# A change to a kernel

A Trainium2 kernel in raw Bass. Each change is traced through the code before it is run; then its result is given, and at the end why.

## The inputs

From the reference program:

~~~python
kernel_name = 'mk_cond_resid_d4_seqx_r2_8e56ab'
~~~

The reference program's inputs, by name, type and shape:

~~~text
x: float32 [2, 2048, 512]
cond_1024: float32 [2, 512]
L0_cond_W1: float32 [512, 512]
L0_cond_b1: float32 [512]
L0_cond_W2: float32 [512, 512]
L0_cond_b2: float32 [512]
L1_cond_Wx: float32 [512, 512]
L1_cond_Wh: float32 [512, 512]
L1_cond_b: float32 [512]
L2_cond_W_router: float32 [8, 1024]
L2_cond_router_bias: float32 [8]
L2_cond_s_w1: float32 [2, 1024, 512]
L2_cond_s_w3: float32 [2, 1024, 512]
L2_cond_s_w2: float32 [2, 512, 1024]
L2_cond_r_w1: float32 [8, 512, 512]
L2_cond_r_w2: float32 [8, 512, 512]
L3_cond_W: float32 [512, 1024]
L3_cond_b: float32 [512]
L3_cond_alpha: float32 [512]
~~~

## The kernel

This version passes the check below. Parts that the changes do not touch are left out, as marked.

~~~python
from contextlib import ExitStack
import numpy as np
import concourse.bass as bass
from concourse import mybir
ALU = mybir.AluOpType
ACT = mybir.ActivationFunctionType
AX = mybir.AxisListType
F32 = mybir.dt.float32
F32R = mybir.dt.float32r
F16 = mybir.dt.float16
I32 = mybir.dt.int32
P = 128
BATCH, TIME, D = 2, 2048, 512
KD = D // P
SEGS = 32
STEPS = TIME // SEGS
LANES = SEGS * BATCH
TOKENS = BATCH * TIME
CHUNK_STEPS = 4
CW = CHUNK_STEPS * LANES
CHUNKS = TOKENS // CW
TOL = 2.0 ** -19
EXPERTS = 8
GW = 512
# ... lines 25 to 29 left out
def scan_layer(nc, name, src, x_in, x_out, cond, ident, ones, warm, rough, leaky, parts, gate=None, ready=None):
    WARM, ROUGH = warm // CHUNK_STEPS, rough // CHUNK_STEPS
    PK = KD // parts
    own = [slice(h * PK, (h + 1) * PK) for h in range(parts)]
    SKIP = CHUNKS - WARM
    assert WARM >= 4
    CHECK_LINKS, MARKS = 4, 4
    with ExitStack() as ctx:
        sb = lambda n, s, d=F32: ctx.enter_context(nc.sbuf_tensor(f"{name}_{n}", s, d))
        sems = []
        def sem(n):
            sems.append(nc.alloc_semaphore(name=f"{name}_{n}"))
            return sems[-1]
        psum = lambda n, s: ctx.enter_context(nc.psum_tensor(f"{name}_{n}", s, F32))
        if gate:
            xs = sb("xs", [P, CHUNKS, KD, CW])
            x_hi = [sb(f"x_hi{i}", [P, KD, CW], F32R) for i in range(2)]
# ... lines 47 to 49 left out
            wraw = sb("wraw", [P, 2, KD, D])
            wr_hi, wr_lo = sb("wr_hi", [P, KD, D], F16), sb("wr_lo", [P, KD, D], F16)
            wx_hi, wx_lo = sb("wx_hi", [P, KD, D], F32R), sb("wx_lo", [P, KD, D], F32R)
            bias = sb("bias", [P, KD])
            scale, inv_scale = sb("scale", [P, 1]), sb("inv_scale", [P, 1])
        else:
            xs, x_hi, x_lo, hist, xo = (ready[n] for n in ("xs", "x_hi", "x_lo", "hist", "xo"))
            wr_hi, wr_lo, wx_hi, wx_lo, b2, inv_scale, decay = (ready[n] for n in ("wr_hi", "wr_lo", "wx_hi", "wx_lo", "b2", "inv_scale", "decay"))
        mx = sb("mx", [P, 4])
        h_hi = sb("h_hi", [P, KD, LANES + BATCH], F16) if gate else ready["h_hi"]
        h_lo = sb("h_lo", [P, KD, LANES + BATCH], F16)
        e_prev, e_diff = sb("e_prev", [P, KD, LANES - BATCH]), sb("e_diff", [P, KD, LANES - BATCH])
        running = sb("running", [1, 1], I32)
        acc = [psum(f"acc{i}", [P, KD, CW]) for i in range(2)]
        pm = psum("pm", [P, 512]) if gate else ready["pm"]
        if leaky:
            hd, ones16, x_scale = ready["hd"], ready["ones16"], ready["x_scale"]
            gt, gz, arg = sb("gt", [P, KD, LANES]), sb("gz", [P, KD, LANES]), sb("arg", [P, KD, LANES])
        if gate:
            w1, w2 = sb("w1", [P, KD, D]), sb("w2", [P, KD, D])
            wrt, b12 = sb("wrt", [P, KD, EXPERTS]), sb("b12", [P, 2, KD])
            pre, sig, hid = (sb(n, [P, KD, BATCH]) for n in ("pre", "sig", "hid"))
            gate2 = sb("gate2", [P, KD, BATCH])
            pg = [psum(f"pg{i}", [P, 512]) for i in range(3)]
# ... lines 74 to 85 stand in the diff
        x_loaded = [sem(f"x_loaded{i}") for i in range(CHUNKS // 2)] if gate else ready["x_loaded"]
        zeroed, w_chain, w_mm = sem("zeroed"), sem("w_chain"), sem("w_mm")
        wr_hi_ready, wx_hi_ready, wr_ready, wx_ready = sem("wr_hi_ready"), sem("wx_hi_ready"), sem("wr_ready"), sem("wx_ready")
        b_ready, bias_set, marked, h0_ready = sem("b_ready"), sem("bias_set"), sem("marked"), sem("h0_ready")
        x_hi_ready, x_ready, bulk_done = sem("x_hi_ready"), sem("x_ready"), sem("bulk_done")
        pre_ready, g_ready, gz_ready, arg_ready = sem("pre_ready"), sem("g_ready"), sem("gz_ready"), sem("arg_ready")
        hi_ready, lo_ready, h32_ready, hd_ready = sem("hi_ready"), sem("lo_ready"), sem("h32_ready"), sem("hd_ready")
# ... lines 93 to 141 left out
        is_end = lambda c, o: o is not None and isinstance(c, int) and c == CHUNKS - 1
        xs_chunk = lambda c: xs[:, bass.ds(c, 1)].rearrange("p o k n -> p (o k) n")
        quarter = lambda c, j: xs[:, bass.ds(c, 1), j, :].rearrange("p o n -> p (o n)")
        with nc.Block(no_gpsimd_drain=True) as block:
            @block.sync
            def _(sp):
                for s in (hi_ready, lo_ready, h32_ready):
                    sp.sem_inc(s, parts)
                sp.sem_inc(hd_ready, parts)
                for s in stored:
                    sp.sem_inc(s, 16)
                sp.sem_inc(summed, 2)
                if gate:
# ... lines 155 to 160 stand in the diff
                    sp.dma_start(b12[:, 1, :], gate["b2"]).then_inc(small_in, 16)
                    sp.dma_start(wrt[:], gate["router_t"]).then_inc(small_in, 16)
                    sp.dma_start(gate["wrx"][:], gate["router_x"]).then_inc(small_in, 16)
                    sp.dma_start(sel[:], gate["sel"]).then_inc(small_in, 16)
                    sp.dma_start(w2[:], gate["w2"]).then_inc(w2_in, 16)
                    sp.dma_start(bias[:], src["b"]).then_inc(b_in, 16)
                    sp.dma_start(wraw[:, 1], src["wx"]).then_inc(wx_in, 16)
                else:
                    ready["last_store"](sp)
                for i in range(CHUNKS // 2):
                    c = (SKIP - SKIP % 2 + 2 * i) % CHUNKS
# ... lines 172 to 179 stand in the diff
                    sp.wait_ge(summed, o + 3)
                    sp.dma_start(x_out[bass.ds(c, 1)].rearrange("o p k n -> p (o k) n"), xo[p]).then_inc(stored[p], 16)
                    if summing[0] and not isinstance(c, int):
                        wait_alone(sp, summed_up, c, 1)
                        sp.dma_start(raw[p], gate["norms"][bass.ds(c + 1, 1)].rearrange("o p r n -> p (o r) n")).then_inc(raw_in[p], 16)
                def full_round(r):
                    summing[0] = gate is not None and isinstance(r, int)
                    full_chunks(sp, r, store)
                    if summing[0]:
                        for i in range(2):
                            sp.wait_ge(raw_in[i], 16 * (1 + (CHUNKS - 4) // 2))
                    if leaky or not isinstance(r, int):
                        for p in range(2):
                            wait_alone(sp, stored[p], r * (CHUNKS // 2) * 16 + 16, 16)
                over_rounds(sp, lambda: None, full_round)
            @block.gpsimd
            def _(pool):
                nc.gpsimd.memset(h_lo[:], 0.0).then_inc(zeroed, 1)
                if gate:
# ... lines 199 to 211 stand in the diff
                    for again in range(MARKS):
                        for i in range(2):
                            for m in range(KD):
                                mm = nc.tensor.matmul(acc[i][:, m, :], zeros[:, 0:P], zeros[:, 0:CW], start=(m % 2 == 0), stop=(m % 2 == 1), skip_group_check=True)
                    mm.then_inc(marked, 1)
# ... lines 217 to 228 stand in the diff
                    nc.tensor.matmul(pm[:, P:P + 1], ones[0:1, :], mx[0:1, 3:4], start=True, stop=True).then_inc(w_mm, 1)
                    pe.wait_ge(small_in, 80)
                    for k in range(KD):
                        mm = nc.tensor.matmul(pg[2][0:BATCH, 0:EXPERTS], cond[:, k, :], wrt[:, k, :], start=(k == 0), stop=(k == KD - 1))
                    mm.then_inc(lt_mm, 1)
                    pe.wait_ge(w2_in, 16)
                    pe.wait_ge(hid_done, 1)
                    gate_rows(hid, w2)
                    pe.wait_ge(row_out, 2)
                    gate_turns()
                    pe.wait_ge(lt_out, 1)
                    nc.tensor.matmul(pg[2][:, EXPERTS:2 * EXPERTS], sel[:], lt2[:], start=True, stop=True).then_inc(lt_mm, 1)
                def bulk(q, p, m, rough):
                    if m == 0:
                        if first_fine(q):
                            pe.wait_ge(wx_ready, 1)
                        if rough:
                            pe.wait_ge(x_hi_ready, q * KD + KD)
# ... lines 247 to 251 left out
                    for k in range(KD):
                        if first_fine(q) and m == 0:
                            pe.wait_ge(x_ready, k + 1)
                        for w, x in (((wx_hi, x_hi),) if rough else ((wx_hi, x_hi), (wx_lo, x_hi), (wx_hi, x_lo))):
                            mm = nc.tensor.matmul(acc[p][:, m, :], w[:, k, cols], x[p][:, k, :],
                                                  start=(not gate and m % 2 == 0 and k == 0 and x is x_hi and w is wx_hi), stop=False, skip_group_check=True)
                    if not gate:
                        mm = nc.tensor.matmul(acc[p][:, m, :], b2[:, cols], ones16, start=False, stop=False, skip_group_check=True)
                    if m == KD - 1:
                        mm.then_inc(bulk_done, 1)
                def chunk(q, p, c, o, u, ahead):
                    rough = rough_chunk(q)
                    for j in range(CHUNK_STEPS):
# ... lines 265 to 267 left out
                        def state(ms, ks, w, h, last=False):
                            for m in range(*ms.indices(KD)):
                                for k in range(*ks.indices(KD)):
                                    mm = nc.tensor.matmul(out[m], w[:, k, m * P:(m + 1) * P], h[:, k, at:at + LANES], start=False,
# ... lines 272 to 276 left out
                        if leaky:
# ... lines 278 to 288 left out
                            state(a, b, wr_hi, h_lo, True).then_inc(pre_ready, 1)
                            state(b, b, wr_hi, h_hi)
                            state(b, b, wr_lo, h_hi)
                            state(b, b, wr_hi, h_lo, True).then_inc(pre_ready, 1)
                        for h in range(0 if leaky else parts):
                            pe.wait_ge(hi_ready, s * parts + h + 1)
                            if not leaky and not rough:
                                pe.wait_ge(h32_ready, (s - ROUGH * CHUNK_STEPS) * parts + h + 1)
# ... lines 297 to 301 left out
                            else:
                                for part in own:
                                    state(part, own[h], wr_hi, h_hi, True).then_inc(pre_ready, 1)
                        if not rough and not leaky:
                            for h in range(parts):
                                pe.wait_ge(lo_ready, (s - ROUGH * CHUNK_STEPS) * parts + h + 1)
                                if h < parts - 1:
                                    state(every, own[h], wr_hi, h_lo)
                                else:
                                    for part in own:
                                        state(part, own[h], wr_hi, h_lo, True).then_inc(pre_ready, 1)
                        if not is_end(c, o):
                            bulk(q + 1, 1 - p, j, rough_chunk(q + 1))
                        if summing[0] and isinstance(c, int) and (c, j) == (14, 0):
                            pe.wait_ge(s_chain, 5)
                            nc.tensor.matmul(pm[0:4, P:2 * P], mxs[:, 0:4], ident[:], start=True, stop=True).then_inc(s_hop, 1)
                        if summing[0] and isinstance(c, int) and (c, j) == (14, 2):
                            pe.wait_ge(s_chain, 7)
# ... lines 320 to 330 stand in the diff
                    summing[0] = gate is not None and isinstance(r, int)
                    if not isinstance(r, int):
                        for m in range(KD):
                            bulk((r - 1) * CHUNKS + WARM, 0, m, False)
                    full_chunks(pe, r, chunk)
                    if gate:
                        idle_products(nc, pg[0][:], wr_hi[:, 0, 0:P], wr_hi[:, 1, :], 7)
                    pe.wait_ge(check, (r - 1) * CHECK_LINKS + 2)
                    nc.tensor.matmul(pm[0:1, 0:P], mx[:, 0:1], ident[:], start=True, stop=True).then_inc(check_row, 1)
                    if gate:
                        idle_products(nc, pg[0][:], wr_hi[:, 0, 0:P], wr_hi[:, 1, :], 4)
                over_rounds(pe, warm_round, full_round)
            @block.scalar
            def _(act):
                def set_bias(p, bank):
                    pair = slice(2 * bank, 2 * bank + 2)
                    nc.scalar.activation(acc[p][:, pair, :], bias[:, pair].unsqueeze(2).broadcast_to([P, 2, CW]), ACT.Copy).then_inc(bias_set, 1)
                def all_read(q, s):
                    act.wait_ge(hi_ready, (s + 1) * parts)
# ... lines 350 to 380 stand in the diff
                    if leaky:
                        nc.scalar.activation(x_hi[p][:, j, :], quarter(c, j), ACT.Copy, scale=x_scale[:, 0:1]).then_inc(x_hi_ready, 1)
                    else:
                        nc.scalar.copy(x_hi[p][:, j, :], quarter(c, j)).then_inc(x_hi_ready, 1)
                def chunk(q, p, c, o, u, ahead):
                    for j in range(CHUNK_STEPS):
                        s = q * CHUNK_STEPS + j
                        cols = slice(j * LANES, (j + 1) * LANES)
                        for h, part in enumerate(own):
                            act.wait_ge(pre_ready, s * parts + h + 1)
                            if leaky:
                                nc.scalar.activation(gt[:, part], acc[p][:, part, cols], ACT.Sigmoid, scale=inv_scale[:, 0:1]).then_inc(g_ready, 1)
                        if j == 0 and o is not None:
                            act.wait_ge(summed, o + 1)
                        for h, part in enumerate(own):
# ... lines 396 to 400 left out
                            nc.scalar.activation(h_hi[:, part, BATCH:], pre_act, ACT.Tanh, scale=in_scale).then_inc(hi_ready, 1)
                            if not rough_chunk(q):
                                nc.scalar.activation(hist[p][:, part, cols], pre_act, ACT.Tanh, scale=in_scale).then_inc(h32_ready, 1)
                        if gate and j == 0 and not (isinstance(q, int) and q == 0):
                            all_read(q, s)
                            set_bias(1 - p, 1)
                        if gate and j == CHUNK_STEPS - 1:
                            all_read(q, s + 1)
                            set_bias(p, 0)
                        if ahead is not None:
                            if j == 0:
                                act.wait_ge(bulk_done, q + 1)
# ... lines 413 to 421 stand in the diff
                        q0 = (r - 1) * CHUNKS + WARM
                        wait_alone(act, bulk_done, q0, WARM)
                        for i in range(2):
                            for k in range(KD):
                                split(q0 + i, i, i, k)
                    full_chunks(act, r, chunk)
                over_rounds(act, warm_round, full_round)
            @block.vector
            def _(dve):
                done = [0]
                def link(ins):
                    done[0] += 1
                    ins.then_inc(w_chain, 1)
                    dve.wait_ge(w_chain, done[0])
                def gate_bias(layer):
                    dve.wait_ge(g_mm, layer + 1)
# ... lines 438 to 445 stand in the diff
                    if rough_chunk(q):
                        return
                    dve.wait_ge(x_hi_ready, q * KD + j + 1)
                    if leaky:
                        nc.vector.scalar_tensor_tensor(x_lo[p][:, j, :], quarter(c, j), x_scale[:, 0:1], x_hi[p][:, j, :], ALU.mult, ALU.subtract).then_inc(x_ready, 1)
                    else:
                        nc.vector.tensor_tensor(x_lo[p][:, j, :], quarter(c, j), x_hi[p][:, j, :].bitcast(F32), ALU.subtract).then_inc(x_ready, 1)
# ... lines 453 to 485 left out
                if gate:
                    dve.wait_ge(wr_in, 16)
                    link(nc.vector.tensor_reduce(mx[:, 2:3], wraw[:, 0], AX.XY, ALU.max, apply_absolute_value=True))
# ... lines 489 to 493 left out
                    nc.vector.tensor_tensor(hid[:], pre[:], sig[:], ALU.mult).then_inc(hid_done, 1)
                    dve.wait_ge(w_mm, 2)
                    link(nc.vector.tensor_scalar(mx[:, 0:1], pm[:, P:P + 1], 2.0 ** -80, 2.0 ** 100, ALU.max, ALU.min))
                    link(nc.vector.tensor_single_scalar(mx[:, 1:2].bitcast(I32), mx[:, 0:1].bitcast(I32), 0x7F800000, ALU.bitwise_and))
                    link(nc.vector.tensor_scalar(inv_scale[:], mx[:, 1:2], 2.0 ** -13, None, ALU.mult))
                    link(nc.vector.tensor_scalar(scale[:].bitcast(I32), mx[:, 1:2].bitcast(I32), -1.0, float((254 + 13) << 23), ALU.mult, ALU.add))
                    dve.wait_ge(b_in, 16)
                    nc.vector.tensor_scalar(bias[:], bias[:], scale[:, 0:1], None, ALU.mult).then_inc(b_ready, 1)
# ... lines 502 to 508 stand in the diff
                dve.wait_ge(zeroed, 2 if gate else 1)
                if gate:
                    link(nc.vector.tensor_copy(h_hi[:, :, 0:BATCH], cond[:]))
                nc.vector.tensor_tensor(h_lo[:, :, 0:BATCH], cond[:], h_hi[:, :, 0:BATCH], ALU.subtract).then_inc(h0_ready, 1)
                if gate:
                    dve.wait_ge(hid_done, 1)
                    gate_bias(1)
# ... lines 516 to 521 stand in the diff
                    dve.wait_ge(check_row, r)
                    tied(nc.vector.tensor_reduce(mx[0:1, 3:4], pm[0:1, 0:P], AX.X, ALU.max))
                    tied(nc.vector.tensor_scalar(running[:], mx[0:1, 3:4], TOL, None, ALU.is_gt))
                def largest(c, j):
                    nc.vector.tensor_reduce(xmax[:, bass.ds(c, 1), j:j + 1].rearrange("p o j -> p (o j)"), quarter(c, j), AX.X, ALU.max,
                                            apply_absolute_value=True)
                def chunk(q, p, c, o, u, ahead):
                    for j in range(CHUNK_STEPS):
                        s = q * CHUNK_STEPS + j
# ... lines 531 to 533 left out
                        fine = s - ROUGH * CHUNK_STEPS
# ... lines 535 to 546 left out
                        if not rough:
                            for h, part in enumerate(own):
                                dve.wait_ge(h32_ready, (fine + 1) * parts + h + 1)
                                dve.wait_ge(hi_ready, (s + 1) * parts + h + 1)
                                nc.vector.tensor_tensor(h_lo[:, part, BATCH:], hist[p][:, part, cols], h_hi[:, part, BATCH:], ALU.subtract).then_inc(lo_ready, 1)
                                if leaky:
                                    nc.vector.tensor_tensor(hd[:, part, BATCH:], hist[p][:, part, cols],
                                                            decay[:, part].unsqueeze(2).broadcast_to([P, KD // parts, LANES]), ALU.mult).then_inc(hd_ready, 1)
# ... lines 555 to 564 left out
                        if gate and o is None and (q, j) == (1, 0):
                            nc.vector.scalar_tensor_tensor(wr_lo[:], wraw[:, 0], scale[:, 0:1], wr_hi[:], ALU.mult, ALU.subtract).then_inc(wr_ready, 1)
# ... lines 567 to 583 left out
                        if gate and o is None:
                            if q == 0:
                                scale_x((SKIP + 3) % CHUNKS, j)
                            else:
                                for i in range(((q - 1) * CHUNK_STEPS + j) * 3, ((q - 1) * CHUNK_STEPS + j) * 3 + 3):
                                    scale_x((SKIP + 4 + i // KD) % CHUNKS, i % KD)
# ... lines 590 to 592 left out
                    ins.then_inc(check, 1)
                    dve.wait_ge(check, (turn[0] - 1) * CHECK_LINKS + turn[1])
                def warm_round():
                    if gate:
                        for k in range(KD):
                            low(0, WARM % 2, SKIP, k)
                        assert (WARM - 1) * CHUNK_STEPS * 3 == (CHUNKS - 4) * KD
# ... lines 600 to 609 stand in the diff
                    warm_chunks(chunk)
                    nc.vector.tensor_copy(e_prev[:], hist[1][:, :, CW - LANES:CW - BATCH])
                def full_round(r):
                    summing[0] = gate is not None and isinstance(r, int)
                    if summing[0]:
                        dve.wait_ge(x_scaled, CHUNKS * KD)
                    if not isinstance(r, int):
                        for i in range(2):
                            for k in range(KD):
                                low((r - 1) * CHUNKS + WARM + i, i, i, k)
                    turn[:] = [r, 0]
                    full_chunks(dve, r, chunk)
                    nc.vector.tensor_copy(e_prev[:], hist[1][:, :, CW - LANES:CW - BATCH])
# ... lines 623 to 626 left out
HID = 16
PIECE = KD * P
TILE = 3 * PIECE
MATRIX = KD * D
# ... lines 631 to 633 left out
SLOT_TILES = (2 * TOKENS + EXPERTS * (P - 1)) // P
SLOTS = SLOT_TILES * P
TILES = TOKENS // P
# ... lines 637 to 642 left out
ROUGH_CHUNK, ROUGH_STEPS, ROUGH_AT = 2, 28, 35
# ... lines 644 to 648 left out
ROWS_RING = 4
# ... lines 650 to 653 left out
def row_ring(keep, t):
    half = t % ROWS_RING
    return keep[("xh", "xl")[half // 2]][0][:, half % 2].rearrange("p k n -> p (k n)")
def next_scan(nc, keep, base):
# ... lines 658 to 663 left out
    xs = put("xs", [P, CHUNKS, KD, CW], F32, CHUNKS * KD * CW)
    x_hi, x_lo, hist, xo = lane("x_hi", F16), lane("x_lo", F16), lane("hist", F32), [t[:] for t in lane("xo", F32)]
# ... lines 666 to 668 left out
    wr_hi, wr_lo = (put(n, [P, KD, D], F16, MATRIX) for n in ("wr_hi", "wr_lo"))
    wx_hi, wx_lo = (put(n, [P, KD, D], F16, MATRIX) for n in ("wx_hi", "wx_lo"))
# ... lines 671 to 685 left out
def shared_part(nc, src, part, keep, x_in, x_out, dram):
    first_part = part == 0
    arena, ident = keep["arena"], keep["ident"]
# ... lines 689 to 696 left out
    with ExitStack() as ctx:
        sb = lambda n, s, d=F32: ctx.enter_context(nc.sbuf_tensor(f"sh{part}_{n}", s, d))
        sem = lambda n: ctx.enter_context(nc.semaphore(f"sh{part}_{n}"))
        psum = lambda n, s: ctx.enter_context(nc.psum_tensor(f"sh{part}_{n}", s, F32))
        stage, xres, xh, xl = (keep[n] for n in ("stage", "xres", "xh", "xl"))
        sig = [sb(f"sig{i}", [P, GW]) for i in range(2)]
# ... lines 703 to 705 left out
        h_lo = [sb(f"h_lo{i}", [P, GW], F16) for i in range(2)]
# ... lines 707 to 719 left out
        x_loaded = [sem("x_loaded0"), sem("x_loaded1")]
# ... lines 721 to 728 left out
        if first_part:
# ... lines 730 to 733 left out
            s, sel, eq, key, one1, one2, both, g = (scratch(TILES * EXPERTS, "p (t e) -> p t e", e=EXPERTS) for _ in range(8))
            top, den, ok, rec = (scratch(TILES) for _ in range(4))
            consts = at[0]
            lanes, token = scratch(P), scratch(TILES)
# ... lines 738 to 760 left out
            la_in, la_hi_ready, la_lo_ready, row_turned, xt_stored, wr_hi_ready, wr_ready, logits_out = (
                sem(n) for n in ("la_in", "la_hi_ready", "la_lo_ready", "row_turned", "xt_stored", "wr_hi_ready", "wr_ready", "logits_out"))
            wrx, wr_both = keep["wrx"], keep["wr_both"]
            wr_hi, wr_lo = wr_both[:, :, 0:EXPERTS], wr_both[:, :, EXPERTS:2 * EXPERTS]
            logits_hi = sem("logits_hi")
            const_in, zeroed, list_ready, list_used, listed = sem("const_in"), sem("zeroed"), sem("list_ready"), sem("list_used"), sem("listed")
        else:
# ... lines 768 to 772 left out
            scan, cond = keep["scan"], keep["cond"]
            brow, b_lo, b2, decay, lk_scale, lk_inv, lk_mx = (keep[n] for n in ("brow", "b_lo", "b2", "decay", "lk_scale", "lk_inv", "lk_mx"))
            lk_px, lk_wx, lk_diag = (keep[n] for n in ("lk_px", "lk_wx", "lk_diag"))
            wr_raw, wx_raw = (stage[q % 2][:].rearrange("p (k n) -> p k n", k=KD) for q in (LOADED, LOADED + 1))
            b_in, b_zeroed, wr_hi_ready, wx_hi_ready, b_lo_ready, split_done = (sem(n) for n in ("b_in", "b_zeroed", "wr_hi_ready", "wx_hi_ready", "b_lo_ready", "split_done"))
# ... lines 778 to 822 left out
        with nc.Block(no_gpsimd_drain=True) as block:
            @block.sync
            def _(sp):
# ... lines 826 to 832 left out
                def load_x(gl):
# ... lines 834 to 836 left out
                    sp.dma_start(xres[slot(gl)][:], x_in[c:c + 2].rearrange("c p k n -> p c k n")).then_inc(x_loaded[slot(gl)], 16)
# ... lines 838 to 848 left out
                def load_look(a):
# ... lines 850 to 854 left out
                    sp.dma_start(la, x_in[2 * a:2 * a + 2].rearrange("c p k n -> p c k n")).then_inc(la_in, 16)
# ... lines 856 to 875 left out
                def load_pair(v):
                    c, half = ROUGH_CHUNK + v // 2, v % 2
# ... lines 878 to 882 left out
                    sp.dma_start(scan["z"][v % 2], x_out[c][:, :, half * 2 * LANES:(half + 1) * 2 * LANES]).then_inc(z_in[v % 2], 16)
# ... lines 884 to 952 left out
            def _(pe):
                def first(n):
# ... lines 955 to 960 left out
                    for half in range(2):
# ... lines 962 to 967 left out
                        for k in range(KD):
# ... lines 969 to 971 left out
                            for w, x in ((hi, xh), (hi + TILE, xh), (hi, xl)):
                                mm = nc.tensor.matmul(p1[u % P1][:], arena[:, w:w + P], x[slot(gl)][:, :, k, :], start=(j == 0), stop=(j == 3 * KD - 1))
                                j += 1
                        mm.then_inc(p1_filled, 1)
                def second(n):
# ... lines 977 to 983 left out
                    for m in range(KD):
                        hi = w0 + m * P
                        for j, (w, h) in enumerate(((hi, h_hi), (hi + TILE, h_hi), (hi, h_lo))):
                            mm = nc.tensor.matmul(p2[m][:], arena[:, w:w + P], h[n % 2][:], start=(i == 0 and j == 0), stop=(i == HID - 1 and j == 2))
                    mm.then_inc(h_used, 1)
                def logits(a):
# ... lines 990 to 994 left out
                    for t in range(GROUP_TILES):
                        for k in range(KD):
                            for x, w in ((la_hi, 2 * EXPERTS), (la_lo, EXPERTS)):
                                mm = nc.tensor.matmul(px[:, 2 * t * EXPERTS:2 * t * EXPERTS + w], x[:, k, t * P:(t + 1) * P], wr_both[:, k, 0:w],
                                                      start=(k == 0 and x is la_hi), stop=(k == KD - 1 and x is la_lo))
                    mm.then_inc(px_filled, 1)
                def spread_max(links, w, turn):
                    pe.wait_ge(chain, links + 2 * turn)
                    if turn == 0:
                        mm = nc.tensor.matmul(px[0:w, 0:P], mxs[:, 0:w], ident[:], start=True, stop=True)
                    else:
                        mm = nc.tensor.matmul(px[:, P:P + w], full[0:w, :], diag[0:w, 0:w], start=True, stop=True)
                    mm.then_inc(hop, 1)
                def rough_step(s):
# ... lines 1009 to 1019 left out
                            nc.tensor.matmul(acc[:, m, :], scan["wx_hi"][:, k, cols], scan["x16"][s // 2 % 2][:, k, s % 2 * LANES:(s % 2 + 1) * LANES],
                                             start=(m == 0 and k == 0), stop=False, skip_group_check=True)
                    for m in range(KD):
                        nc.tensor.matmul(acc[:, m, :], b2[:, m * P:(m + 1) * P], scan["ones16"][:, 0:LANES], start=False, stop=False, skip_group_check=True)
                    for m in range(KD):
                        for k in range(KD):
                            mm = nc.tensor.matmul(acc[:, m, :], scan["wr_hi"][:, k, m * P:(m + 1) * P], scan["h_hi"][:, k, BATCH:], start=False,
# ... lines 1027 to 1031 left out
                for n in range(ITEMS):
# ... lines 1033 to 1042 left out
                        nc.tensor.matmul(px[:, P:P + 2], keep["ones"][0:2, :], lk_diag[0:2, 0:2], start=True, stop=True).then_inc(hop, 1)
                    if first_part and n == ROUTE_AT + 2:
                        pe.wait_ge(chain, CHOSEN)
                        for h in range(2):
                            mm = nc.tensor.matmul(px[:, h * P:(h + 1) * P], both[:, h * 16:(h + 1) * 16, :].rearrange("p t e -> p (t e)"), full, start=True, stop=True)
# ... lines 1048 to 1054 left out
                    if first_part and 0 <= u < LISTS:
                        pe.wait_ge(list_ready, u + 1)
                        for i in range(LISTED):
                            mm = nc.tensor.matmul(px[:, 0:SLOT_TILES], at_lane[u % 2][:, i, :], in_tile[u % 2][:, i, 0:SLOT_TILES],
# ... lines 1059 to 1180 left out
            def _(dve):
# ... lines 1182 to 1378 left out
                def scan_scale(step):
# ... lines 1380 to 1419 left out
                    elif step == 6:
                        dve.wait_ge(wr_hi_ready, 1)
# ... lines 1422 to 1424 left out
                        nc.vector.tensor_copy(scan["h_hi"][:, :, 0:BATCH], cond[:]).then_inc(rough_room, 1)
                    elif step == 7:
                        nc.vector.tensor_tensor(scan["hd"][:, :, 0:BATCH], cond[:], decay[:].unsqueeze(2).broadcast_to([P, KD, BATCH]), ALU.mult).then_inc(hd_ready, 1)
# ... lines 1428 to 1441 left out
                if first_part:
# ... lines 1443 to 1448 left out
                    dve.wait_ge(wr_hi_ready, 1)
                    nc.vector.scalar_tensor_tensor(wr_lo, wrx[:], scl[:, 3:4], wr_hi, ALU.mult, ALU.subtract).then_inc(wr_ready, 1)
# ... lines 1451 to 1453 left out
                for n in range(ITEMS):
# ... lines 1455 to 1457 left out
                    nc.vector.scalar_tensor_tensor(half_h[n % 2][:], sig[n % 2][:], 2.0 ** -41, p1[2 * n % P1][:], ALU.mult, ALU.mult).then_inc(p1_free, 1)
# ... lines 1459 to 1464 left out
                    nc.vector.tensor_tensor(h_lo[n % 2][:], full_h[n % 2][:], h_hi[n % 2][:], ALU.subtract).then_inc(h_ready, 1)
# ... lines 1466 to 1494 left out
                    else:
# ... lines 1496 to 1501 left out
                        v, half = divmod(n - (ROUGH_AT - 2), 2)
# ... lines 1503 to 1516 left out
            def _(pool):
                if first_part:
                    token_of = keep["token_of"]
                    nc.clear_and_free_semaphores(keep["spent"])
                    nc.gpsimd.memset(full, 1.0).then_inc(zeroed, 1)
# ... lines 1522 to 1527 left out
                else:
                    nc.gpsimd.memset(b2[:], 0.0).then_inc(b_zeroed, 1)
# ... lines 1530 to 1555 left out
def routed_part(nc, src, keep, x_in, x_out, dram):
# ... lines 1557 to 1563 left out
    with ExitStack() as ctx:
        sb = lambda n, s, d=F32: ctx.enter_context(nc.sbuf_tensor(f"ro_{n}", s, d))
        sem = lambda n: ctx.enter_context(nc.semaphore(f"ro_{n}"))
        psum = lambda n, s, d=F32: ctx.enter_context(nc.psum_tensor(f"ro_{n}", s, d))
# ... lines 1568 to 1573 left out
        pf, py = [psum(f"pf{i}", [P, D]) for i in range(2)], [psum(f"py{i}", [P, D]) for i in range(2)]
        rows_in = keep["rows_in"]
        stage_in, x_loaded, xh_ready, xl_ready = sem("stage_in"), sem("x_loaded"), sem("xh_ready"), sem("xl_ready")
# ... lines 1577 to 1579 left out
        with nc.Block(no_gpsimd_drain=True) as block:
# ... lines 1581 to 1587 left out
            def _(sp):
# ... lines 1589 to 1603 left out
                for t in range(SLOT_TILES):
# ... lines 1605 to 1611 left out
                    if t in LEAD_AT:
                        q = LEAD_AT.index(t)
                        sp.dma_start(keep["stage"][q][:, 0:TILE], src["shared_w"][q + 1]).then_inc(stage_in, 16)
                    if t == X_AT + 2:
# ... lines 1616 to 1618 left out
                        sp.dma_start(xres[:], x_in[c:c + 2].rearrange("c p k n -> p c k n")).then_inc(x_loaded, 16)
# ... lines 1620 to 1623 left out
            def _(pe):
                def product(out, a, e, w0):
                    i = 0
                    for k in range(KD):
                        for lhs, w in ((0, 0), (0, MATRIX), (D, 0)):
                            mm = nc.tensor.matmul(out, a[:, lhs + k * P:lhs + (k + 1) * P],
# ... lines 1630 to 1633 left out
                def first(t, e):
# ... lines 1635 to 1652 left out
            def _(act):
                def leave(t):
# ... lines 1655 to 1657 left out
                    nc.scalar.activation(y[t % 2], py[t % 2][:], ACT.Copy, scale=2.0 ** -12).then_inc(y_ready, 1)
                for t in range(SLOT_TILES):
# ... lines 1660 to 1662 left out
                    nc.scalar.activation(h[t % 2], pf[t % 2][:], ACT.Gelu, scale=fac[:, 2:3]).then_inc(g_done, 1)
# ... lines 1664 to 1666 left out
                    nc.scalar.activation(hs[t % 2][:, 0:D], h[t % 2], ACT.Copy, scale=fac[:, 3:4]).then_inc(hh_ready, 1)
                    if t >= LAG:
                        leave(t - LAG)
                    if SPLIT_AT <= t < SPLIT_AT + KD:
                        act.wait_ge(x_loaded, 16)
                        nc.scalar.activation(xh[:, :, t - SPLIT_AT, :], xres[:, :, t - SPLIT_AT, :], ACT.Copy, scale=scl[:, 0:1]).then_inc(xh_ready, 1)
# ... lines 1673 to 1675 left out
            def _(dve):
                add_shared(nc, keep, 0, (PART_GROUPS - 1) % 2)
                for t in range(SLOT_TILES):
                    dve.wait_ge(hh_ready, t + 1)
                    nc.vector.scalar_tensor_tensor(hs[t % 2][:, D:2 * D], h[t % 2], fac[:, 3:4], hs[t % 2][:, 0:D], ALU.mult, ALU.subtract).then_inc(hs_ready, 1)
# ... lines 1681 to 1685 left out
def build(nc, src, out, x2, x3, dram):
    with ExitStack() as ctx:
        sb = lambda n, s, d=F32: ctx.enter_context(nc.sbuf_tensor(n, s, d))
        ident, ones, ident16 = sb("ident", [P, P]), sb("ones", [4, P]), sb("ident16", [P, P], F16)
        cond, lt, wrx = sb("cond", [P, KD, BATCH]), sb("lt", [P, EXPERTS]), sb("wrx", [P, KD, EXPERTS])
        sums = sb("sums", [P, NORMS_S + NORMS_R, KD])
# ... lines 1692 to 1698 stand in the diff
        sem = lambda n: ctx.enter_context(nc.semaphore(n))
        pair = lambda n, d: [sm(f"{n}{i}", [P, 2, KD, CW], d) for i in range(2)]
        base = nc.sbuf_base
        keep = {**kept, "spent": spent, "x2_stored": x2_stored, "cond": cond, "ident": ident, "ones": ones, "arena": sm("arena", [P, ARENA], F16),
                "xres": [xres0, sm("xres1", [P, 2, KD, CW])], "xh": pair("xh", F16), "xl": pair("xl", F16),
                "wr_both": sm("router_both", [P, KD, 2 * EXPERTS], F16), "gsel": sm("gsel", [P, 2, TILES]), "slots": sm("slots", [P, 2, TILES], I32),
                "token_of": sm("token_of", [P, SLOT_TILES], I32), "owner": sm("owner", [1, SLOT_TILES], I32),
                "brow": sm("brow", [1, D]), "b_lo": sm("b_lo", [1, D], F16), "b2": sm("b2", [P, D], F16), "decay": sm("decay", [P, KD]),
                "lk_scale": sm("lk_scale", [P, 1]), "lk_inv": sm("lk_inv", [P, 1]), "lk_mx": sm("lk_mx", [P, 6]),
                "lk_px": sm("lk_px", [P, 1]), "lk_wx": sm("lk_wx", [P, 1]), "lk_diag": sm("lk_diag", [2, 3]),
                "p2": [ctx.enter_context(nc.psum_tensor(f"p2_{i}", [P, GW], F32)) for i in range(KD)], "p2_free": [sem(f"p2_free{i}") for i in range(2)],
                "xt_in": [sem(f"xt_in{i}") for i in range(4)], "y_stored": [sem(f"y_stored{i}") for i in range(2)],
                "stored": [sem(f"stored{i}") for i in range(2)], "rows_in": [sem(f"rows_in{i}") for i in range(ROWS_RING)],
                "lk_loaded": [sem(f"lk_loaded{i}") for i in range(CHUNKS // 2)]}
# ... lines 1713 to 1718 left out
def layout(inputs):
# ... lines 1720 to 1735 left out
    norms = np.concatenate([blocks("s_w1", "s_w3", "s_w2"), leads])
# ... lines 1737 to 1740 left out
    offset = np.concatenate([moved, total], axis=1).reshape(2, P, -1).transpose(1, 0, 2).reshape(P, -1)
    upper = np.triu(np.ones((P, P)), 1)
    each = lambda v: np.tile(np.ravel(v), (P, 1))
    before = each(np.less.outer(e, e).T)
    route_const = np.concatenate([each(np.arange(P)), np.arange(TOKENS).reshape(TILES, P).T - 2048, upper, offset, before, each(np.arange(EXPERTS, 0, -1)), each(np.arange(SLOT_TILES + 1) * P)],
                                 axis=1).astype(np.float32)
    return {
        "x": np.ascontiguousarray(x),
        "cond": np.ascontiguousarray(a["cond_1024"].T.reshape(KD, P, BATCH).transpose(1, 0, 2)),
        "w1": rows(a["L0_cond_W1"].T), "b1": column(a["L0_cond_b1"]),
        "w2": rows(a["L0_cond_W2"].T), "b2": column(a["L0_cond_b2"]),
        "l1_wx": rows(a["L1_cond_Wx"]), "l1_wr": rows(a["L1_cond_Wh"]), "l1_b": column(a["L1_cond_b"]),
        "l3_wr": rows(w3[:, :D].T), "l3_wx": rows(w3[:, D:].T), "l3_b": a["L3_cond_b"].reshape(1, D),
        "l3_alpha": column(a["L3_cond_alpha"]),
        "router_x": rows(wr[:, :D].T), "router_t": rows(wr[:, D:].T), "router_bias": a["L2_cond_router_bias"],
# ... lines 1756 to 1761 stand in the diff
        y.reshape(CHUNKS, P, KD, CHUNK_STEPS, SEGS, BATCH).transpose(5, 4, 0, 3, 2, 1).reshape(BATCH, TIME, D))
def declare(nc, arrays):
    from concourse import mybir as _mybir
    src = {n: nc.dram_tensor(f"in_{n}", a.shape, _mybir.dt.from_np(a.dtype), kind="ExternalInput").ap() for n, a in arrays.items()}
    shape = (CHUNKS, P, KD, CW)
    out = nc.dram_tensor("out_0", shape, F32, kind="ExternalOutput").ap()
    x2 = nc.dram_tensor("x2", shape, F32, kind="Internal").ap()
    x3 = nc.dram_tensor("x3", shape, F32, kind="Internal").ap()
    dram = {"xt": nc.dram_tensor("x2_rows", (TOKENS, 2 * D), F16, kind="Internal").ap(),
            "y": nc.dram_tensor("routed_rows", (SLOTS, D), F32, kind="Internal").ap()}
    return src, out, x2, x3, dram
# ... lines 1773 to 1780 left out
~~~

## The check

Each version is built for the chip and then run in the instruction-level simulator with its race detector on. The run must end, and the outputs must be finite and agree with the reference within bounds. A version can fail by a data race, a semaphore race, a deadlock, NaN or inf, wrong values, a read of memory that it has not written, or a refusal by the build. The simulator fills memory that was never written with NaN and refuses most reads of bytes that still belong to an earlier tile. The race detector takes semaphore waits and drains, with what follows from them, as order. Queue order serves between TensorE's matmuls and transposes, except in the row-tile case below; on another engine it does not order a compute instruction's write after an earlier compute instruction's read, whatever the distance. It also counts as data races, when nothing orders them, two engines on one PSUM bank and 32-partition quadrant, reads included; two matmuls from different row tiles of one tiling mode into one bank and quadrant; and two Pool instructions in which different Q7 cores both read or both write the same 16 partitions, the cores being counted from each operand's start partition. A wait on an engine's compute instruction covers its earlier compute instructions. Most reads of SBUF or PSUM bytes last written under another tensor's name are refused, padding included.

## Change 1, to the kernel above

~~~diff
--- before.py
+++ after.py
@@ -74,12 +74,13 @@
             cond_in, ident_in, w1_in, w2_in, small_in = sem("cond_in"), sem("ident_in"), sem("w1_in"), sem("w2_in"), sem("small_in")
             row_mm, row_out, g_mm, lt_mm, lt_out = (sem(n) for n in ("row_mm", "row_out", "g_mm", "lt_mm", "lt_out"))
             pre_done, sig_done, hid_done, gate_done = (sem(n) for n in ("pre_done", "sig_done", "hid_done", "gate_done"))
-            grow, xmax = sb("grow", [BATCH, D]), sb("xmax", [P, CHUNKS, CHUNK_STEPS])
+            grow, gather = sb("grow", [P, D]), sb("gather", [P, BATCH])
+            xmax = sb("xmax", [P, CHUNKS, CHUNK_STEPS])
             mxs, top, diag = sb("mxs", [P, 4]), sb("top", [4, 1]), sb("diag", [4, 4])
             lt2, sel = sb("lt2", [BATCH, EXPERTS]), sb("sel", [BATCH, P])
             inv, scl, fac = gate["inv"], gate["scl"], gate["fac"]
             s_chain, s_hop = sem("s_chain"), sem("s_hop")
-            x_scaled = sem("x_scaled")
+            x_scaled, late_in = sem("x_scaled"), sem("late_in")
             raw = [b[:].rearrange("p (k n) -> p k n", k=KD) for b in gate["stage"]]
             raw_in, summed_up = [sem("raw_in0"), sem("raw_in1")], sem("summed_up")
         wr_in, wx_in, b_in = sem("wr_in"), sem("wx_in"), sem("b_in")
@@ -155,6 +156,7 @@
                     sp.dma_start(cond[:], gate["cond"]).then_inc(cond_in, 16)
                     sp.dma_start(w1[:], gate["w1"]).then_inc(w1_in, 16)
                     sp.dma_start(ident[:], gate["ident"]).then_inc(ident_in, 16)
+                    sp.dma_start(gather[:], gate["gather"]).then_inc(ident_in, 16)
                     sp.dma_start(wraw[:, 0], src["wr"]).then_inc(wr_in, 16)
                     sp.dma_start(ones[:], gate["ones"]).then_inc(ident_in, 16)
                     sp.dma_start(b12[:, 0, :], gate["b1"]).then_inc(small_in, 16)
@@ -172,8 +174,10 @@
                     if gate or c // 2 not in ready["loaded"]:
                         if not gate:
                             sp.wait_ge(*ready["stored"])
-                        sp.dma_start(xs[:, c:c + 2], x_in[c:c + 2].rearrange("c p k n -> p c k n")).then_inc(x_loaded[c // 2], 16)
+                        c0 = SKIP if gate and c < SKIP < c + 2 else c
+                        sp.dma_start(xs[:, c0:c + 2], x_in[c0:c + 2].rearrange("c p k n -> p c k n")).then_inc(x_loaded[c // 2], 16)
                 if gate:
+                    sp.dma_start(xs[:, SKIP - 1:SKIP], x_in[SKIP - 1:SKIP].rearrange("c p k n -> p c k n")).then_inc(late_in, 16)
                     for i in range(2):
                         sp.dma_start(raw[1 - i], gate["norms"][i]).then_inc(raw_in[1 - i], 16)
                 def store(q, p, c, o, u, ahead):
@@ -199,13 +203,17 @@
                     nc.gpsimd.memset(h_hi[:], 0.0).then_inc(zeroed, 1)
             @block.tensor
             def _(pe):
+                def clear_rows():
+                    zeros = h_lo[:].rearrange("p k n -> p (k n)")
+                    for half in range(2):
+                        nc.tensor.matmul(pg[0][:, half * CW:(half + 1) * CW], zeros[:, 0:P], zeros[:, 0:CW], start=(half == 0), stop=(half == 1), skip_group_check=True)
                 def gate_rows(x, w):
                     for k in range(KD):
-                        mm = nc.tensor.matmul(pg[0][0:BATCH, :], x[:, k, :], w[:, k, :], start=(k == 0), stop=(k == KD - 1))
+                        mm = nc.tensor.matmul(pg[0][32 * k:32 * k + BATCH, :], x[:, k, :], w[:, k, :], start=False, stop=True, skip_group_check=True)
                     mm.then_inc(row_mm, 1)
                 def gate_turns():
                     for m in range(KD):
-                        mm = nc.tensor.matmul(pg[1][:, BATCH * m:BATCH * m + BATCH], grow[:, m * P:(m + 1) * P], ident[0:BATCH, 0:BATCH], start=True, stop=True)
+                        mm = nc.tensor.matmul(pg[1][:, BATCH * m:BATCH * m + BATCH], grow[:, m * P:(m + 1) * P], gather[:], start=True, stop=True)
                     mm.then_inc(g_mm, 1)
                 def mark():
                     zeros = h_lo[:].rearrange("p k n -> p (k n)")
@@ -217,12 +225,14 @@
                 if gate:
                     pe.wait_ge(zeroed, 1)
                     mark()
+                    clear_rows()
                     pe.wait_ge(cond_in, 16)
                     pe.wait_ge(w1_in, 16)
                     gate_rows(cond, w1)
                     pe.wait_ge(row_out, 1)
-                    pe.wait_ge(ident_in, 32)
+                    pe.wait_ge(ident_in, 48)
                     gate_turns()
+                    clear_rows()
                     pe.wait_ge(w_chain, 1)
                     nc.tensor.matmul(pm[0:1, 0:P], mx[:, 2:3], ident[:], start=True, stop=True).then_inc(w_mm, 1)
                     pe.wait_ge(w_chain, 2)
@@ -320,11 +330,11 @@
                             nc.tensor.matmul(pm[:, 2 * P:2 * P + 4], ones[:], diag[:], start=True, stop=True).then_inc(s_hop, 1)
                 def warm_round():
                     if gate:
-                        pe.wait_ge(wx_hi_ready, 1)
+                        pe.wait_ge(wx_hi_ready, 2)
                     for m in range(KD):
                         bulk(0, WARM % 2, m, rough_chunk(0))
                     if gate:
-                        pe.wait_ge(wr_hi_ready, 1)
+                        pe.wait_ge(wr_hi_ready, 2)
                     pe.wait_ge(h0_ready, 1)
                     warm_chunks(chunk)
                 def full_round(r):
@@ -350,31 +360,32 @@
                     if not rough_chunk(q):
                         act.wait_ge(h32_ready, (s - ROUGH * CHUNK_STEPS + 1) * parts)
                 if gate:
+                    act.wait_ge(zeroed, 1)
+                    nc.scalar.activation(sig[:], h_lo[:, :, 0:BATCH], ACT.Sigmoid)
                     act.wait_ge(row_mm, 1)
-                    nc.scalar.copy(grow[:], pg[0][0:BATCH, :]).then_inc(row_out, 1)
+                    nc.scalar.copy(grow[:], pg[0][:]).then_inc(row_out, 1)
                     act.wait_ge(pre_done, 1)
                     nc.scalar.activation(sig[:], pre[:], ACT.Sigmoid).then_inc(sig_done, 1)
                     act.wait_ge(wr_in, 16)
                     act.wait_ge(w_chain, 6)
-                    nc.scalar.activation(wr_hi[:], wraw[:, 0], ACT.Copy, scale=scale[:, 0:1]).then_inc(wr_hi_ready, 1)
+                    nc.scalar.activation(wr_hi[:, 0:2], wraw[:, 0, 0:2], ACT.Copy, scale=scale[:, 0:1]).then_inc(wr_hi_ready, 1)
                     act.wait_ge(b_ready, 1)
                     act.wait_ge(marked, 1)
-                    for bank in range(2):
-                        set_bias(WARM % 2, bank)
+                    set_bias(WARM % 2, 0)
                     act.wait_ge(wx_in, 16)
-                    nc.scalar.activation(wx_hi[:], wraw[:, 1], ACT.Copy, scale=scale[:, 0:1]).then_inc(wx_hi_ready, 1)
+                    nc.scalar.activation(wx_hi[:, 0:2], wraw[:, 1, 0:2], ACT.Copy, scale=scale[:, 0:1]).then_inc(wx_hi_ready, 1)
                     act.wait_ge(pre_done, 2)
                     act.wait_ge(hid_done, 1)
                     nc.scalar.activation(sig[:], pre[:], ACT.Sigmoid).then_inc(sig_done, 1)
+                    nc.scalar.activation(wx_hi[:, 2:4], wraw[:, 1, 2:4], ACT.Copy, scale=scale[:, 0:1]).then_inc(wx_hi_ready, 1)
+                    set_bias(WARM % 2, 1)
                     for bank in range(2):
                         set_bias((1 + WARM) % 2, bank)
                 else:
                     act.sem_inc(x_hi_ready, 2 * KD)
                 def split(q, p, c, j):
                     if isinstance(q, int) and isinstance(c, int):
-                        if gate and c == SKIP:
-                            act.wait_ge(x_scaled, j + 1)
-                        elif gate and j == 0:
+                        if gate and j == 0:
                             act.wait_ge(x_scaled, ((c - SKIP) % CHUNKS + 1) * KD)
                         elif j == 0 and c % 2 == 0:
                             act.wait_ge(x_loaded[c // 2], 16)
@@ -413,9 +424,8 @@
                             split(q + 2, p, ahead, j)
                 def warm_round():
                     if gate:
-                        for i in range(2):
-                            for k in range(KD):
-                                split(i, (i + WARM) % 2, SKIP + i, k)
+                        for k in range(KD):
+                            split(1, (1 + WARM) % 2, SKIP + 1, k)
                     warm_chunks(chunk)
                 def full_round(r):
                     if not isinstance(r, int):
@@ -438,8 +448,8 @@
                     nc.vector.tensor_tensor(pre[:], pg[1][:, 0:KD * BATCH].rearrange("p (m b) -> p m b", b=BATCH),
                                             b12[:, layer, :].unsqueeze(2).broadcast_to([P, KD, BATCH]), ALU.add).then_inc(pre_done, 1)
                 def scale_x(c, k):
-                    if (c % 2 == 0 or c == SKIP) and k == 0:
-                        dve.wait_ge(x_loaded[c // 2], 16)
+                    if c % 2 == 0 and k == 0:
+                        dve.wait_ge(late_in if c == SKIP - 1 else x_loaded[c // 2], 16)
                     part = xs[:, c, k, :].rearrange("p (n b) -> p n b", b=BATCH)
                     nc.vector.tensor_tensor(part, part, gate2[:, k, :].unsqueeze(1).broadcast_to([P, CW // BATCH, BATCH]), ALU.mult).then_inc(x_scaled, 1)
                 def low(q, p, c, j):
@@ -502,7 +512,8 @@
                     dve.wait_ge(lt_mm, 1)
                     nc.vector.tensor_copy(lt2[:], pg[2][0:BATCH, 0:EXPERTS]).then_inc(lt_out, 1)
                     dve.wait_ge(row_mm, 2)
-                    nc.vector.tensor_copy(grow[:], pg[0][0:BATCH, :]).then_inc(row_out, 1)
+                    nc.vector.tensor_copy(grow[:], pg[0][:]).then_inc(row_out, 1)
+                    nc.vector.tensor_scalar(wr_hi[:, 2:4], wraw[:, 0, 2:4], scale[:, 0:1], None, ALU.mult).then_inc(wr_hi_ready, 1)
                 else:
                     dve.sem_inc(x_ready, KD)
                     ready["last_sum"]()
@@ -516,6 +527,10 @@
                     dve.wait_ge(sig_done, 2)
                     nc.vector.tensor_scalar(gate2[:], sig[:], 2.0, None, ALU.add).then_inc(gate_done, 1)
                     dve.wait_ge(gate_done, 1)
+                    dve.wait_ge(x_loaded[SKIP // 2], 16)
+                    for k in range(KD):
+                        lanes, first = (a.rearrange("p (n b) -> p n b", b=BATCH) for a in (xs[:, SKIP, k, :], x_hi[WARM % 2][:, k, :]))
+                        nc.vector.tensor_tensor(first, lanes, gate2[:, k, :].unsqueeze(1).broadcast_to([P, CW // BATCH, BATCH]), ALU.mult).then_inc(x_hi_ready, 1)
                     for k in range(KD):
                         scale_x(SKIP, k)
                 def compare(r):
@@ -600,10 +615,10 @@
                         for i in range(1, 3):
                             for k in range(KD):
                                 scale_x((SKIP + i) % CHUNKS, k)
-                        dve.wait_ge(wr_hi_ready, 1)
+                        dve.wait_ge(wr_hi_ready, 2)
                         dve.wait_ge(lt_mm, 2)
                         nc.vector.tensor_copy(gate["lt"][:], pg[2][:, EXPERTS:2 * EXPERTS])
-                        dve.wait_ge(wx_hi_ready, 1)
+                        dve.wait_ge(wx_hi_ready, 2)
                         nc.vector.scalar_tensor_tensor(wx_lo[:], wraw[:, 1], scale[:, 0:1], wx_hi[:], ALU.mult, ALU.subtract).then_inc(wx_ready, 1)
                     for k in range(KD):
                         low(1, (1 + WARM) % 2, SKIP + 1, k)
@@ -1692,7 +1707,7 @@
         inv, scl, fac = sb("inv", [P, 6]), sb("scl", [P, 6]), sb("fac", [P, 6])
         stage, xres0 = [sb(f"stage{i}", [P, MATRIX]) for i in range(2)], sb("xres0", [P, 2, KD, CW])
         l1 = {"wx": src["l1_wx"], "wr": src["l1_wr"], "b": src["l1_b"]}
-        gate = {n: src[n] for n in ("ident", "ones", "cond", "w1", "w2", "b1", "b2", "router_t", "router_x", "sel", "norms")}
+        gate = {n: src[n] for n in ("ident", "ones", "cond", "w1", "w2", "b1", "b2", "router_t", "router_x", "sel", "gather", "norms")}
         kept = {"lt": lt, "wrx": wrx, "sums": sums, "inv": inv, "scl": scl, "fac": fac, "ident16": ident16, "stage": stage}
         spent, x2_stored, further = scan_layer(nc, "rnn", l1, src["x"], x2, cond, ident, ones, 20, 8, False, 1, {**gate, **kept, "xres": xres0})
         sm = lambda n, s, d=F32: ctx.enter_context(nc.sbuf_tensor(n, s, d))
@@ -1756,6 +1771,7 @@
         "shared_w": np.ascontiguousarray(shared), "routed_w": np.ascontiguousarray(routed),
         "norms": np.ascontiguousarray(norms), "norms_r": np.ascontiguousarray(blocks("r_w1", "r_w2")), "route_const": route_const,
         "ident": np.eye(P, dtype=np.float32), "ones": np.ones((4, P), np.float32), "sel": np.equal.outer(np.arange(BATCH), np.arange(P) % BATCH).astype(np.float32),
+        "gather": np.equal.outer(np.arange(P) % 32, np.arange(BATCH)).astype(np.float32),
     }
 def restore(y):
     return np.ascontiguousarray(
~~~

### Trace

1. Hunks in order.
- `grow` grows from [BATCH, D] to [P, D]. New `gather` [P, 2] and new semaphore `late_in`.
- Sync: `gather` is loaded on `ident_in`. Pair c=10 is cut to chunk 11 alone on `x_loaded[5]`, and chunk 10 is loaded last on `late_in`.
- TensorE: `clear_rows` zeroes `pg[0]`. `gate_rows` writes four partition groups with start=False. `gate_turns` contracts with `gather`. The `ident_in` wait becomes 48.
- Warm round on TensorE: `wx_hi_ready` and `wr_hi_ready` are awaited at 2.
- ScalarE: an early Sigmoid of `h_lo` into `sig`; whole-bank copy into `grow`; halves of `wr_hi` and `wx_hi`; `set_bias` reordered; the c == SKIP branch of `split` removed; the warm round splits only q=1.
- VectorE: the wait in `scale_x` changes; whole-bank `grow` copy; `wr_hi[:, 2:4]`; a new loop writes `x_hi[1]` from `xs[:, SKIP]`; waits at 2.
- Host: `gather` joins the `gate` dict and `layout`.

2. SBUF growth. `grow` took 2048 bytes per partition before and still does, because allocation reserves all partitions. `gather` adds 8 bytes plus any padding. The growth is small and no sum is needed.

3. `clear_rows`. CW = 4·64 = 256. `zeros` is `h_lo` flattened: 4·66 = 264 fp16 columns, so 0:256 fits. Half 0 starts, clears the bank's bits and writes zero to columns 0:256. Half 1 has start=False on clear bits and so overwrites with zero. All 128 partitions hold 0 with bits set. By the Trainium skill's PSUM page, a later matmul without the first flag then adds where the bit is set, onto 0. The first call follows `pe.wait_ge(zeroed, 1)`.

Does `h_lo` still hold zeros at the second call? VectorE writes `h_lo[:, :, 0:BATCH]` only after `dve.wait_ge(w_mm, 2)`, and TensorE issues those matmuls after the second `clear_rows`. Yes.

4. `gate_rows`. Outputs are partitions 0:2, 32:34, 64:66 and 96:98, with 128 contraction rows each. Starts 0/32/64/96 are the legal column tiles, and the row tile is the same for all four, so no row-tile conflict arises. Rows 32k+b hold the partial of piece k, and the other rows are 0.

`gate_turns` gives sum over p of grow[p, i]·(p % 32 == b), which is the sum of the four partials. The shape is [128,128]ᵀ·[128,2] into [128,2]. The value is right.

The bank is reused after `pe.wait_ge(row_out, 1)`, so ScalarE's read is over. VectorE's second write of `grow` follows `row_mm` at 2, which covers the first `gate_turns`.

5. `ident_in`. Three loads (ident, gather, ones) give 48, and the wait is 48. `small_in` still has five loads, 80. Both agree.

6. Early Sigmoid. `sig` is written and then written again on ScalarE. Between them stand `row_out`, the TensorE turns and `act.wait_ge(pre_done, 1)`, which depend on the later ScalarE copy, so the first write is covered. Its read of `h_lo` is covered for VectorE the same way, before `h_lo` is changed. Closed.

7. Loads. WARM = 5, ROUGH = 2, SKIP = 11, CHUNKS = 16. The loop gives c = 10, 12, 14, 0, 2, 4, 6, 8. At c=10 the test `c < SKIP < c + 2` gives c0 = 11.

Who waits for chunk 10? `scale_x` visits 11, 12, 13, 14 and then (15 + i // 4) % 16 for i up to 47, ending at 26 % 16 = 10. There `late_in` is awaited at k = 0. Chunk 11 has the explicit `dve.wait_ge(x_loaded[SKIP // 2], 16)`. In `full_round` VectorE waits `x_scaled` at 64. The layer without a gate keeps c0 = c. Closed.

8. `wr_hi_ready` receives one increment from ScalarE and one from VectorE. Every printed wait before use asks for 2, so either order is harmless. `wx_hi_ready` has two ScalarE increments and is awaited at 2. VectorE's half reads `scale` after its `link`.

Can the new order hang? ScalarE waits `pre_done` at 2, which needs `g_mm` 2, `row_out` 2 and `row_mm` 2. None of those needs the second ScalarE halves. VectorE's first wait on `wx_hi_ready` comes in the warm round, after `gate2`, and between its two `wx_hi` halves ScalarE waits only for `pre_done` and `hid_done`. `set_bias` still runs bank 0 then 1 for buffer 1, then buffer 0. No cycle is visible.

9. `x_hi_ready` now has two writers. VectorE gives 1..4. ScalarE's `split(1, 0, 12, 0)` first waits `x_scaled` at ((12−11)%16+1)·4 = 8. That value needs `scale_x` on 11 and 12, issued on VectorE after the four `x_hi` products, so increments 5..8 come after 1..4. TensorE's wait for q=0 is 4 and can be met by VectorE alone. No semaphore race. In `full_round` VectorE waits for `x_scaled` at `CHUNKS * KD` = 64, so by then the `xs` of c = 11 is fully scaled.

10. The new VectorE loop and its neighbours. First loop, k = 0..3: `nc.vector.tensor_tensor(first, lanes, gate2...)` reads `xs[:, 11, k, :]` and writes `x_hi[1][:, k, :]`, incrementing `x_hi_ready`. The next loop is `scale_x(SKIP, k)`, whose `tensor_tensor(part, part, ...)` writes `xs[:, 11, k, :]` in place.

Is anything awaited between the read and the write? In `scale_x` the guard is now `c % 2 == 0 and k == 0`. With c = 11 it is false, so no wait runs there. The old guard's wait was on `x_loaded` in any case. No `dve.wait_ge(x_hi_ready, ...)` stands between the loops, and `low` returns early for q = 0.
- k=0: the read is instruction 1 and the write is instruction 5, with three products between.
- k=3: the read is instruction 4 and the write is instruction 8.

11. Could queue order close this? The check states that on an engine other than TensorE, queue order does not order a write after an earlier read, whatever the distance. The surrounding code treats it so: `dve.wait_ge(hid_done, 1)` precedes `gate_bias(1)`, which rewrites `pre` after VectorE's own read, and ScalarE's `all_read` precedes `set_bias`. The waits just before the new loop (`gate_done`, `x_loaded`) precede the reads and cannot cover them. No other engine's signal enters between instructions 1 and 8. The pair is unordered for every k.

12. Values, were the race ignored: `x_hi` = rounded x·gate2, as the former copy of the scaled chunk gave, and q = 0 is rough, so `x_lo` is unused. The numbers themselves would be right.

13. Weighing. The partition-group products, the split load and the two-writer semaphores close. The write of `xs[:, 11, k, :]` after VectorE's own unawaited read stays open on every schedule, and it comes early in the run. The forecast is a data race on `xs` between the new `x_hi` product and `scale_x(SKIP, k)`.

Verdict before the run: it fails with a data race (chance of passing: 5 in 100).

### Result

The version passed the check. It also gave the right result on a Trainium2 chip.

## Why change 1 passed

A near version failed with a semaphore race:

~~~text
SemaphoreRace: DVE (I-3202) waits for semaphore $128 rnn_x_loaded5 >= 16, which can be met by SP (I-73) (incremented it to 16) and also by SP (I-81) (incremented it to 32): on hardware the wait may pass after either.
~~~

From that version to this one:

~~~diff
--- before.py
+++ after.py
@@ -81,5 +81,5 @@
             inv, scl, fac = gate["inv"], gate["scl"], gate["fac"]
             s_chain, s_hop = sem("s_chain"), sem("s_hop")
-            x_scaled = sem("x_scaled")
+            x_scaled, late_in = sem("x_scaled"), sem("late_in")
             raw = [b[:].rearrange("p (k n) -> p k n", k=KD) for b in gate["stage"]]
             raw_in, summed_up = [sem("raw_in0"), sem("raw_in1")], sem("summed_up")
@@ -178,5 +178,5 @@
                         sp.dma_start(xs[:, c0:c + 2], x_in[c0:c + 2].rearrange("c p k n -> p c k n")).then_inc(x_loaded[c // 2], 16)
                 if gate:
-                    sp.dma_start(xs[:, SKIP - 1:SKIP], x_in[SKIP - 1:SKIP].rearrange("c p k n -> p c k n")).then_inc(x_loaded[SKIP // 2], 16)
+                    sp.dma_start(xs[:, SKIP - 1:SKIP], x_in[SKIP - 1:SKIP].rearrange("c p k n -> p c k n")).then_inc(late_in, 16)
                     for i in range(2):
                         sp.dma_start(raw[1 - i], gate["norms"][i]).then_inc(raw_in[1 - i], 16)
@@ -450,5 +450,5 @@
                 def scale_x(c, k):
                     if c % 2 == 0 and k == 0:
-                        dve.wait_ge(x_loaded[c // 2], 32 if c == SKIP - 1 else 16)
+                        dve.wait_ge(late_in if c == SKIP - 1 else x_loaded[c // 2], 16)
                     part = xs[:, c, k, :].rearrange("p (n b) -> p n b", b=BATCH)
                     nc.vector.tensor_tensor(part, part, gate2[:, k, :].unsqueeze(1).broadcast_to([P, CW // BATCH, BATCH]), ALU.mult).then_inc(x_scaled, 1)
~~~

The pass rests on every arrival in the split pair 10/11 having its own signal. With `SKIP` = 11, `c0 = SKIP if gate and c < SKIP < c + 2 else c` loads only chunk 11 on `x_loaded[5]`. Chunk 10 is loaded last with `.then_inc(late_in, 16)`, and `scale_x` waits on `late_in` for it.

The near version put both loads on `x_loaded[SKIP // 2]`. DVE's wait for 16, likely the one before the new `x_hi` loop, could be met by I-73 or by I-81, as the message says. The Trainium skill's DMA page gives the chip's side: with two DMAs in flight on one semaphore, one's early engine completions fill the other's count. Chunk 11 could then be read before it had landed. That rule decides the near case.

In this version the early gate waits on chunk 11's load alone. `x_hi_ready` counts stay ordered too: ScalarE's first `split` waits for `x_scaled` at 8, which follows DVE's four products.

The write of `xs[:, 11]` after DVE's own read has no wait in the printed lines. By the check's stated rule it is unordered, yet no race was reported. The Trainium skill's PSUM page describes the Vector queue as strict FIFO, and three products lie between each pair. The chip run was right. Why the detector stayed silent is not shown.

The trace in hindsight. Steps 11 and 13 carry the wrong forecast; step 12, on the values, holds. Step 10 correctly found no wait between the read of `xs[:, SKIP, k, :]` and `scale_x(SKIP, k)`. Step 11 applied the stated rule, and step 13 raised it to a race "on every schedule". The run contradicts that certainty. The neighbours in step 11, `hid_done` before `gate_bias(1)` and `all_read` before `set_bias`, show care elsewhere, but do not show what the detector does with this pair. The printed code shows no ordering line that was missed, so it alone would not have refuted the rule as stated.

Step 10 also says that `low` returns early for q = 0. That is true, but its printed call `low(0, WARM % 2, SKIP, k)` stands in `warm_round`, after both loops, so the remark had no bearing.

Step 7 reached the separate `late_in` and step 9 the counts of the two-writer semaphore. Both hold on recount: 26 % 16 = 10, and ScalarE's first wait is 8. Step 7 did not say why the late load needs its own semaphore. No second fault was named.

To carry over. When one load is split into an early and a late DMA, check that no wait for the first can be met by the second's increments; the DMA page asks for one semaphore per transfer in flight.
